# A change to a kernel

A Trainium2 kernel in raw Bass. Each change is traced through the code before it is run; then its result is given, and at the end why.

## The inputs

From the reference program:

~~~python
kernel_name = 'mk_xattn_ffn_d1_seqx_r8_7d802f'
~~~

The reference program's inputs, by name, type and shape:

~~~text
x: float32 [8, 56, 128]
ctx_768: float32 [8, 1500, 96]
L0_xattn_Wq: float32 [128, 512]
L0_xattn_Wk: float32 [96, 512]
L0_xattn_Wv: float32 [96, 512]
L0_xattn_Wout: float32 [512, 128]
L0_xattn_bout: float32 [128]
L0_ffn_clip_x: float32 [1]
L0_ffn_clip_down: float32 [1]
L0_ffn_w_gate: float32 [352, 128]
L0_ffn_w_up: float32 [352, 128]
L0_ffn_w_down: float32 [128, 352]
~~~

## The kernel

This version passes the check below. Parts that the changes do not touch are left out, as marked.

~~~python
import concourse.bass as bass
from concourse import mybir
from contextlib import ExitStack
F32 = mybir.dt.float32
F32R = mybir.dt.float32r
BF16 = mybir.dt.bfloat16
ACT = mybir.ActivationFunctionType
ALU = mybir.AluOpType
AX = mybir.AxisListType
B, S, D = 8, 56, 128
M, C = 1500, 96
H, DH = 8, 64
F = 352
KT = 125
T = M // KT
HQ = H * S
G = 4
GQ = HQ // G
MC = 500
NM = M // MC
CHUNKS = G * NM
PAIRS = B // 2
TOK = 2 * S
ALLTOK = B * S
LAG = 3
RING = 4
SCALE = DH ** -0.5
EPS = 1e-5
QMAX = 127.0
ROUND = 1.5 * 2.0 ** 23
FT = [(0, 128), (128, 128), (256, 96)]
def program(nc, x_d, ctxT_d, ctx_d, wqT_d, wkT_d, wvT_d, wout_d, bout_d, clipx_d, clipd_d,
            wg_d, wu_d, wd_d, out_d):
    stack = ExitStack()
    with stack:
        def sb(name, shape, dt=F32):
            return stack.enter_context(nc.sbuf_tensor(name, shape, dt))
        def ps(name, cols=512, dt=F32):
            return stack.enter_context(nc.psum_tensor(name, [128, cols], dt))
        def sem(name):
            return stack.enter_context(nc.semaphore(name))
        ident = sb("ident", [128, 128])
# ... lines 43 to 45 left out
        wqk = sb("wqk", [D, H, C])
        wvo = sb("wvo", [C, H, D])
        bout = sb("bout", [TOK, D])
        clips = sb("clips", [128, 2])
        sig127 = sb("sig127", [128, 2])
        x_in = sb("x_in", [TOK, PAIRS, D])
        xb = sb("xb", [TOK, PAIRS, D])
# ... lines 53 to 59 left out
        xnT = sb("xnT", [D, ALLTOK])
        x1_now = sb("x1_now", [TOK, D])
        x1 = sb("x1", [TOK, PAIRS, D])
        xh = sb("xh", [TOK, PAIRS, D])
        stats2, mv2 = sb("stats2", [TOK, 6]), sb("mv2", [TOK, 2])
        veps2, rstd2, nt2 = sb("veps2", [TOK, 1]), sb("rstd2", [TOK, 1]), sb("nt2", [TOK, 1])
        q_hi = sb("q_hi", [C, B, HQ], F32R)
        q_lo = sb("q_lo", [C, B, HQ], F32R)
        q_now = [sb(f"q_now{p}", [C + 1, HQ], F32R) for p in range(2)]
# ... lines 69 to 75 left out
        maxima = [sb(f"maxima{p}", [GQ, G]) for p in range(2)]
# ... lines 77 to 79 left out
        den_t = sb("den_t", [32, HQ])
        inv_t = sb("inv_t", [C, HQ // 32])
        inv = sb("inv", [C, HQ])
        attn = sb("attn", [C, H, 2, S])
# ... lines 84 to 92 left out
        wscale, winv = sb("wscale", [128, 7]), sb("winv", [128, 7])
        xmax = sb("xmax", [TOK, PAIRS])
        xmax1 = sb("xmax1", [TOK, 1])
        xs = sb("xs", [128, 3])
        xscale = sb("xscale", [128, 6])
# ... lines 98 to 102 left out
        hmax = sb("hmax", [128, 3])
# ... lines 104 to 109 left out
        p_s = [ps(f"p_s{i}") for i in range(2)]
        p_m = ps("p_m", NM * 512)
        p_o = [ps(f"p_o{i}") for i in range(2)]
        p_x = ps("p_x")
        p_mb = [p_m[:, 512 * i:512 * i + 512] for i in range(NM)]
        q_banks = [p_s[0], p_s[1], p_o[0], p_o[1]]
        g_banks = [p_s[0], p_s[1], p_x]
        u_banks = p_mb
        names = """x_loaded qk_loaded vo_loaded bias_loaded ffn_loaded ident_made consts_made
            ln_step pow_made xn_made xnT_made xnT_copied wqk_made wqk_copied wvo_made wvo_copied
            q_made q_hi_made q_lo_made ones_made q_copied
            ctxT_hi_made ctxT_lo_made ctx_hi_made ctx_lo_made
            max_scored chunk_max_made max_made scored exp_made lo_made pv_done norm_step attn_made
            projected x1_made ln2_step veps2_made pow2_made xh_made
            w_step w_step2 warm_made w_quantised wT_made wT_copied clip_exp clip_step
            xhT_made xhT_copied xmax_step xmax_spread x_quantised gate_made up_made silu_made h_step
            hmax_ready hmax_spread h_step2 q_full_made last_attn_made x1T_made x1T_copied h_quantised y_made y_step out_stored act_warm""".split()
        sems = {n: sem(n) for n in names}
        s = type("Sems", (), sems)
        ctxT_loaded = [sem(f"ctxT_loaded{p}") for p in range(2)]
        ctx_loaded = [sem(f"ctx_loaded{p}") for p in range(2)]
        max_moved = [sem(f"max_moved{p}") for p in range(2)]
        block = stack.enter_context(nc.Block())
        def batches(eng, batch):
            batch(0, 0, 0, True, False)
            with eng.Fori(1, PAIRS) as i:
                batch(2 * i - 1, 1, i - 1, False, False)
                batch(2 * i, 0, i, False, False)
            batch(B - 1, 1, PAIRS - 1, False, True)
        @block.sync
        def _(sp):
            def load_ctx(b, par, half):
                sp.dma_start(ctxT_in[par][:, :], ctxT_d[bass.ds(b, 1), :, :].rearrange("o c m -> (o c) m"))\
                    .then_inc(ctxT_loaded[par], 16)
                sp.dma_start(ctx_in[par][:, :, :].rearrange("k t c -> k (t c)"),
                             ctx_d[bass.ds(b, 1), :, :].rearrange("o k n -> (o k) n"))\
                    .then_inc(ctx_loaded[par], 16)
            def move_max(b, par):
                for g in range(G):
                    sp.wait_ge(s.max_made, G * b + g + 1)
                    sp.dma_start(q_now[par][C:C + 1, g * GQ:(g + 1) * GQ].bitcast(F32),
                                 maxima[par][:, g:g + 1]).then_inc(max_moved[par], 16)
            sp.dma_start(x_in[:, :, :], x_d).then_inc(s.x_loaded, 16)
            sp.dma_start(wqT[:, :, :], wqT_d).then_inc(s.qk_loaded, 16)
            load_ctx(0, 0, 0)
            sp.wait_ge(s.qk_loaded, 32)
            load_ctx(1, 1, 0)
            sp.dma_start(wg[:, 0:2, :], wg_d[0:256, :].rearrange("(t p) h -> p t h", p=128)).then_inc(s.ffn_loaded, 16)
            sp.dma_start(wg[0:96, 2, :], wg_d[256:F, :]).then_inc(s.ffn_loaded, 16)
            sp.dma_start(wu[:, 0:2, :], wu_d[0:256, :].rearrange("(t p) h -> p t h", p=128)).then_inc(s.ffn_loaded, 16)
            sp.dma_start(wu[0:96, 2, :], wu_d[256:F, :]).then_inc(s.ffn_loaded, 16)
            sp.dma_start(wd[:, :], wd_d).then_inc(s.ffn_loaded, 16)
            move_max(0, 0)
            def load_second_next(b, par, half):
                sp.wait_ge(s.ctxT_lo_made, b + 1)
                sp.wait_ge(s.ctx_lo_made, b + 1)
                load_ctx(b + 2, par, half)
            load_second_next(0, 0, 0)
            move_max(1, 1)
# ... lines 169 to 180 left out
        def _(pool):
            pool.memset(ident[:, :], 0.0).then_inc(s.ident_made, 1)
            pool.wait_ge(s.ident_made, 1)
            pool.memset(minus_half[:, :], -0.5).then_inc(s.consts_made, 1)
# ... lines 185 to 187 left out
            pool.wait_ge(s.ident_made, 2)
            pool.tensor_copy(ident16[:, :], ident[:, :]).then_inc(s.ident_made, 1)
            pool.wait_ge(s.ident_made, 3)
            pool.wait_ge(s.ln_step, 3)
# ... lines 192 to 198 left out
            for h in range(H):
                pool.wait_ge(s.q_full_made, h + 1)
                pool.tensor_tensor(q_lo[:, :, h * S:(h + 1) * S],
                                   e_full[0:C, h % RING, :].rearrange("p (b i) -> p b i", i=S),
                                   q_hi[:, :, h * S:(h + 1) * S], ALU.subtract).then_inc(s.q_lo_made, 1)
            def batch(b, par, half, first, last):
                for t in range(T):
                    n = T * b + t
                    k = t % RING
                    pool.wait_ge(s.exp_made, 2 * n + 2)
                    pool.tensor_tensor(e_lo[:, k, :], e_full[:, k, :], e_hi[:, k, :], ALU.subtract)\
                        .then_inc(s.lo_made, 1)
                    if not first and not last and par == 0 and t == 10:
                        pool.wait_ge(s.veps2_made, half)
                        pool.tensor_tensor(rstd2[:, :], veps2[:, :], minus_half[:, 0:1], ALU.pow)\
                            .then_inc(s.pow2_made, 1)
            batches(pool, batch)
            pool.wait_ge(s.veps2_made, PAIRS)
            pool.tensor_tensor(rstd2[:, :], veps2[:, :], minus_half[:, 0:1], ALU.pow).then_inc(s.pow2_made, 1)
        @block.scalar
        def _(act):
            act.wait_ge(s.warm_made, 1)
            act.activation(warm[:, :], warm[:, :], ACT.Exp).then_inc(s.act_warm, 1)
            act.dma_start(wkT[:, :, :], wkT_d).then_inc(s.qk_loaded, 16)
            act.dma_start(clips[:, 0:1], clipx_d).then_inc(s.bias_loaded, 16)
            act.dma_start(clips[:, 1:2], clipd_d).then_inc(s.bias_loaded, 16)
            act.dma_start(bout[:, :], bout_d).then_inc(s.bias_loaded, 16)
            act.dma_start(wvT[:, :, :], wvT_d).then_inc(s.vo_loaded, 16)
            act.dma_start(wout[:, :, :], wout_d).then_inc(s.vo_loaded, 16)
            act.wait_ge(s.bias_loaded, 48)
            act.activation(sig127[:, :], clips[:, :], ACT.Exp, scale=-1.0).then_inc(s.clip_exp, 1)
            for k in range(2):
                act.wait_ge(s.wqk_made, k + 1)
                act.activation(wqk[:, 4 * k:4 * k + 4, :],
                               p_mb[k][:, 0:4 * C].rearrange("p (h c) -> p h c", c=C), ACT.Copy)\
                    .then_inc(s.wqk_copied, 1)
            act.wait_ge(s.xnT_made, 1)
            act.activation(xnT[:, :], p_x[:, 0:ALLTOK], ACT.Copy).then_inc(s.xnT_copied, 1)
            for h in range(H):
                q_psum = q_banks[h % 4][0:C, 0:ALLTOK]
                act.wait_ge(s.q_made, h + 1)
                act.activation(q_hi[:, :, h * S:(h + 1) * S], q_psum.rearrange("p (b i) -> p b i", i=S), ACT.Copy)\
                    .then_inc(s.q_hi_made, 1)
                if h >= RING:
                    act.wait_ge(s.q_lo_made, h - RING + 1)
                act.activation(e_full[0:C, h % RING, :], q_psum, ACT.Copy).then_inc(s.q_full_made, 1)
                if h % 2:
                    act.wait_ge(s.q_hi_made, h + 1)
                    cols = slice((h - 1) * S, (h + 1) * S)
                    act.activation(q_now[0][0:C, cols], q_hi[:, 0, cols], ACT.Copy).then_inc(s.q_copied, 1)
            def copy_q(b, par):
                act.activation(q_now[par][0:C, :], q_hi[:, bass.ds(b, 1), :].rearrange("c o n -> c (o n)"),
                               ACT.Copy).then_inc(s.q_copied, 1)
            def split_ctx_hi(b, par, half, part):
                if part == 0:
                    act.wait_ge(ctx_loaded[par], 16 * half + 16)
                tiles = slice(part * 3, part * 3 + 3)
                act.activation(ctx_hi[par][:, tiles, 0:C], ctx_in[par][:, tiles, :], ACT.Copy)\
                    .then_inc(s.ctx_hi_made, 1)
            def batch(b, par, half, first, last):
                if not last:
                    copy_q(b + 1, 1 - par)
                for t in range(T):
                    n = T * b + t
                    k = t % RING
                    if first and t in (2, 6):
                        part = t // 4
                        act.wait_ge(s.wvo_made, part + 1)
                        act.activation(wvo[:, 4 * part:4 * part + 4, :],
                                       p_x[0:C, 0:4 * D].rearrange("p (h c) -> p h c", c=D), ACT.Copy)\
                            .then_inc(s.wvo_copied, 1)
                    if not last and t in (4, 6, 8, 10):
                        split_ctx_hi(b + 1, 1 - par, half + par, t // 2 - 2)
                    act.wait_ge(s.scored, n + 1)
                    if not (first and t < RING):
                        act.wait_ge(s.pv_done, n - RING + 1)
                    act.activation(e_hi[:, k, :], p_s[t % 2][0:KT, 0:HQ], ACT.Exp, scale=SCALE)\
                        .then_inc(s.exp_made, 1)
                    act.activation(e_full[:, k, :], p_s[t % 2][0:KT, 0:HQ], ACT.Exp, scale=SCALE)\
                        .then_inc(s.exp_made, 1)
            batches(act, batch)
            act.activation(warm[:, :], sig127[0:1, :], ACT.Silu).then_inc(s.act_warm, 1)
            act.wait_ge(s.xhT_made, 1)
            act.activation(xhT[:, :], p_s[1][:, 0:ALLTOK], ACT.Copy).then_inc(s.xhT_copied, 1)
            act.wait_ge(s.x1T_made, 1)
            act.activation(x1T[:, :], p_s[0][:, 0:ALLTOK], ACT.Copy).then_inc(s.x1T_copied, 1)
            act.wait_ge(s.xmax_step, 5)
            for f, (f0, fn) in enumerate(FT):
                act.wait_ge(s.gate_made, f + 1)
                act.activation(silu[0:fn, f, :], g_banks[f][0:fn, 0:ALLTOK], ACT.Silu,
                               scale=xscale[0:fn, f:f + 1]).then_inc(s.silu_made, 1)
        @block.vector
        def _(dve):
            dve.memset(warm[:, :], 0.0).then_inc(s.warm_made, 1)
            dve.memset(wmax[:, :], 1.0).then_inc(s.w_step, 1)
            dve.wait_ge(s.x_loaded, 16)
            for p in range(PAIRS):
# ... lines 296 to 301 left out
            dve.wait_ge(s.ln_step, 2)
            dve.tensor_scalar(veps[:, :], mv[:, :, 1], EPS, None, ALU.add).then_inc(s.ln_step, 1)
            dve.wait_ge(s.ln_step, 3)
            dve.wait_ge(s.pow_made, 1)
            newton(dve, rstd[:, :], nt[:, :], veps[:, :], s.ln_step, 3)
            for p in range(PAIRS):
                dve.tensor_scalar(xn[:, p, :], x_in[:, p, :], mv[:, p, 0:1], rstd[:, p:p + 1],
                                  ALU.subtract, ALU.mult).then_inc(s.xn_made, 1)
            def split_ctxT_hi(b, par, half, first=False):
                dve.wait_ge(ctxT_loaded[par], 16 * half + 16)
                if not first:
                    dve.wait_ge(s.scored, T * (b - 1))
                dve.tensor_copy(ctxT_hi[par][0:C, :], ctxT_in[par][:, :]).then_inc(s.ctxT_hi_made, 1)
            def split_ctxT_lo(b, par):
                dve.wait_ge(s.ctxT_hi_made, b + 1)
                dve.tensor_tensor(ctxT_lo[par][:, :], ctxT_in[par][:, :], ctxT_hi[par][0:C, :], ALU.subtract)\
                    .then_inc(s.ctxT_lo_made, 1)
            def split_ctx_lo(b, par):
                dve.wait_ge(s.ctx_hi_made, 4 * (b + 1))
                dve.tensor_tensor(ctx_lo[par][:, :, :], ctx_in[par][:, :, :], ctx_hi[par][:, :, 0:C],
                                  ALU.subtract).then_inc(s.ctx_lo_made, 1)
            def chunk(b, c):
                dve.wait_ge(s.max_scored, CHUNKS * b + c + 1)
                dve.reduce_max(chunk_max[:, c // NM, c % NM:c % NM + 1], p_mb[c % NM][0:GQ, 0:MC], AX.X)\
                    .then_inc(s.chunk_max_made, 1)
            def group(b, par, g):
                dve.wait_ge(s.chunk_max_made, CHUNKS * b + NM * g + NM)
                dve.reduce_max(maxima[par][:, g:g + 1], chunk_max[:, g, :], AX.X).then_inc(s.max_made, 1)
            split_ctxT_hi(0, 0, 0, True)
            for c in range(CHUNKS):
                chunk(0, c)
                if c >= NM and c % NM == 0:
                    group(0, 0, c // NM - 1)
            group(0, 0, G - 1)
            split_ctxT_lo(0, 0)
            dve.wait_ge(ctx_loaded[0], 16)
            dve.tensor_copy(ctx_hi[0][:, :, 0:C], ctx_in[0][:, :, :]).then_inc(s.ctx_hi_made, 4)
            split_ctx_lo(0, 0)
            def normalise(b, par, step):
                done = 5 * b
                if step == 0:
                    dve.wait_ge(s.pv_done, T * b + T)
                    dve.transpose(den_t[:, :], p_o[par][C:128, 0:HQ]).then_inc(s.norm_step, 1)
                elif step == 1:
                    dve.wait_ge(s.norm_step, done + 1)
                    dve.reciprocal(inv_t[0:32, :], den_t[:, :].rearrange("p (k j) -> p k j", j=32)[:, :, 0])\
                        .then_inc(s.norm_step, 1)
                elif step == 2:
                    dve.wait_ge(s.norm_step, done + 2)
                    dve.tensor_copy(inv_t[32:64, :], inv_t[0:32, :]).then_inc(s.norm_step, 1)
                    dve.tensor_copy(inv_t[64:96, :], inv_t[0:32, :]).then_inc(s.norm_step, 1)
                elif step == 3:
                    dve.wait_ge(s.norm_step, done + 4)
                    dve.transpose(inv[:, :], inv_t[:, :].unsqueeze(2).to_broadcast([C, HQ // 32, 32]))\
                        .then_inc(s.norm_step, 1)
                else:
                    dve.wait_ge(s.norm_step, done + 5)
                    dve.tensor_tensor(attn[:, :, par, :], p_o[par][0:C, 0:HQ].rearrange("p (h i) -> p h i", i=S),
                                      inv[:, :].rearrange("p (h i) -> p h i", i=S), ALU.mult)\
                        .then_inc(s.attn_made, 1)
            def normalise_last():
                base, par = 5 * (B - 1), 1
                dve.wait_ge(s.pv_done, T * B)
                for half in range(2):
                    cols = slice(half * (HQ // 2), (half + 1) * (HQ // 2))
                    blocks = slice(half * (HQ // 64), (half + 1) * (HQ // 64))
                    heads = slice(half * (H // 2), (half + 1) * (H // 2))
                    dve.transpose(den_t[:, cols], p_o[par][C:128, cols]).then_inc(s.norm_step, 1)
                    dve.wait_ge(s.norm_step, base + 1)
                    dve.reciprocal(inv_t[0:32, blocks],
                                   den_t[:, cols].rearrange("p (k j) -> p k j", j=32)[:, :, 0]).then_inc(s.norm_step, 1)
                    dve.wait_ge(s.norm_step, base + 2)
                    dve.tensor_copy(inv_t[32:64, blocks], inv_t[0:32, blocks]).then_inc(s.norm_step, 1)
                    dve.tensor_copy(inv_t[64:96, blocks], inv_t[0:32, blocks]).then_inc(s.norm_step, 1)
                    dve.wait_ge(s.norm_step, base + 4)
                    dve.transpose(inv[:, cols], inv_t[:, blocks].unsqueeze(2).to_broadcast([C, HQ // 64, 32]))\
                        .then_inc(s.norm_step, 1)
                    dve.wait_ge(s.norm_step, base + 5)
                    dve.tensor_tensor(attn[:, heads, par, :], p_o[par][0:C, cols].rearrange("p (h i) -> p h i", i=S),
                                      inv[:, cols].rearrange("p (h i) -> p h i", i=S), ALU.mult)\
                        .then_inc(s.last_attn_made, 1)
                    base += 5
            def residual(p, step):
                if step == 0:
                    dve.wait_ge(s.projected, p + 1)
                    dve.tensor_tensor(x1_now[:, :], p_x[0:TOK, 0:D],
                                      xb[:, bass.ds(p, 1), :].rearrange("t o n -> t (o n)"), ALU.add)\
                        .then_inc(s.x1_made, 1)
                elif step == 1:
                    dve.wait_ge(s.x1_made, p + 1)
                    dve.bn_stats(stats2[:, :], x1_now[:, :]).then_inc(s.ln2_step, 1)
                elif step == 2:
                    dve.wait_ge(s.ln2_step, 6 * p + 1)
                    dve.tensor_scalar(x1[:, bass.ds(p, 1), :].rearrange("t o n -> t (o n)"), x1_now[:, :],
                                      1.0, None, ALU.mult)
                    dve.bn_aggr(mv2[:, :], stats2[:, :]).then_inc(s.ln2_step, 1)
                else:
                    dve.wait_ge(s.ln2_step, 6 * p + 2)
                    dve.tensor_scalar(veps2[:, :], mv2[:, 1:2], EPS, None, ALU.add).then_inc(s.veps2_made, 1)
            def layernorm2(p):
                dve.wait_ge(s.pow2_made, p + 1)
                newton(dve, rstd2[:, :], nt2[:, :], veps2[:, :], s.ln2_step, 6 * p + 2)
                dve.tensor_scalar(xh[:, bass.ds(p, 1), :].rearrange("t o n -> t (o n)"), x1_now[:, :],
                                  mv2[:, 0:1], rstd2[:, :], ALU.subtract, ALU.mult).then_inc(s.xh_made, 1)
            dve.memset(hmax[:, :], 0.0).then_inc(s.attn_made, 1)
            dve.wait_ge(s.bias_loaded, 48)
            dve.tensor_tensor(xb[:, :, :], x_in[:, :, :],
                              bout[:, :].unsqueeze(1).to_broadcast([TOK, PAIRS, D]), ALU.add)
            dve.wait_ge(s.clip_exp, 1)
            dve.tensor_scalar(sig127[:, :], sig127[:, :], 1.0, QMAX, ALU.add, ALU.mult).then_inc(s.clip_step, 1)
            dve.wait_ge(s.clip_step, 1)
            dve.reciprocal(sig127[:, :], sig127[:, :]).then_inc(s.clip_step, 1)
            def quantise_weights():
                dve.wait_ge(s.ffn_loaded, 80)
                for k, w in ((0, wg), (3, wu)):
                    dve.reduce_max(wmax[:, k:k + 2], w[:, 0:2, :], AX.X, apply_absolute_value=True)
                    dve.reduce_max(wmax[0:96, k + 2:k + 3], w[0:96, 2, :], AX.X, apply_absolute_value=True)
                dve.reduce_max(wmax[:, 6:7], wd[:, :], AX.X, apply_absolute_value=True).then_inc(s.w_step, 1)
                dve.wait_ge(s.w_step, 2)
                dve.tensor_scalar(wscale[:, :], wmax[:, :], 1.0 / QMAX, None, ALU.mult).then_inc(s.w_step, 1)
                dve.wait_ge(s.w_step, 3)
                dve.reciprocal(winv[:, :], wscale[:, :]).then_inc(s.w_step, 1)
                dve.wait_ge(s.w_step, 4)
                jobs = [(w[0:fn, f, :], q[0:fn, f, :], winv[0:fn, k + f:k + f + 1], slice((k + f) * D, (k + f + 1) * D))
                        for k, w, q in ((0, wg, wg_q), (3, wu, wu_q)) for f, (_, fn) in enumerate(FT)]
                jobs += [(wd[:, :], wd_q[:, :], winv[:, 6:7], slice(6 * D, 6 * D + F))]
                for w, q, r, cols in jobs:
                    dve.tensor_scalar(wt1[0:w.shape[0], cols], w, r, ROUND, ALU.mult, ALU.add).then_inc(s.w_step, 1)
                for n, (w, q, r, cols) in enumerate(jobs):
                    fn = w.shape[0]
                    dve.wait_ge(s.w_step, 5 + n)
                    dve.tensor_scalar(wt2[0:fn, cols], wt1[0:fn, cols], ROUND, QMAX, ALU.subtract, ALU.min)\
                        .then_inc(s.w_step2, 1)
                for n, (w, q, r, cols) in enumerate(jobs):
                    dve.wait_ge(s.w_step2, 1 + n)
                    dve.tensor_scalar(q, wt2[0:w.shape[0], cols], -QMAX - 1, None, ALU.max)\
                        .then_inc(s.w_quantised, 1)
            def copy_weights():
                src = p_x[:, :].bitcast(BF16)
                for k, dst in enumerate((wgT[:, :], wuT[:, :], wdT[:, :, :])):
                    dve.wait_ge(s.wT_made, k + 1)
                    if k < 2:
                        dve.tensor_copy(dst, src[:, 0:F]).then_inc(s.wT_copied, 1)
                    else:
                        dve.tensor_copy(dst[:, 0:2, :], src[:, 0:2 * D].rearrange("p (f n) -> p f n", n=D))
                        dve.tensor_copy(dst[0:96, 2, :], src[0:96, 2 * D:3 * D]).then_inc(s.wT_copied, 1)
            def batch(b, par, half, first, last):
                nxt, nhalf = b + 1, half + par
                if last:
                    for step in range(5):
                        normalise(b - 1, 1 - par, step)
                    quantise_weights()
                    copy_weights()
                    return
                split_ctxT_hi(nxt, 1 - par, nhalf, first)
                for c in range(CHUNKS):
                    chunk(nxt, c)
                    if not first and 2 <= c <= 6:
                        normalise(b - 1, 1 - par, c - 2)
                    if not first and par == 0 and 8 <= c:
                        residual(half - 1, c - 8)
                    if c >= NM and c % NM == 0:
                        group(nxt, 1 - par, c // NM - 1)
                group(nxt, 1 - par, G - 1)
                split_ctxT_lo(nxt, 1 - par)
                if not first and par == 0:
                    layernorm2(half - 1)
                split_ctx_lo(nxt, 1 - par)
            batches(dve, batch)
            dve.reduce_max(xmax[:, 0:3], xh[:, 0:3, :], AX.X, apply_absolute_value=True)
            normalise_last()
            for step in range(4):
                residual(PAIRS - 1, step)
            layernorm2(PAIRS - 1)
            dve.wait_ge(s.xh_made, PAIRS)
            dve.reduce_max(xmax[:, 3:4], xh[:, 3, :], AX.X, apply_absolute_value=True).then_inc(s.xmax_step, 1)
            dve.wait_ge(s.xmax_step, 1)
            dve.reduce_max(xmax1[:, :], xmax[:, :], AX.X).then_inc(s.xmax_step, 1)
            dve.wait_ge(s.xmax_spread, 1)
            dve.reduce_max(xs[:, 0:1], p_mb[0][:, 0:TOK], AX.X).then_inc(s.xmax_step, 1)
            dve.wait_ge(s.xmax_step, 3)
            dve.tensor_scalar(xs[:, 1:2], xs[:, 0:1], sig127[:, 0:1], None, ALU.mult).then_inc(s.xmax_step, 1)
            dve.wait_ge(s.xmax_step, 4)
            dve.reciprocal(xs[:, 2:3], xs[:, 1:2])
            dve.tensor_scalar(xscale[:, :], wscale[:, 0:6], xs[:, 1:2], None, ALU.mult).then_inc(s.xmax_step, 1)
            dve.wait_ge(s.xmax_step, 5)
            dve.wait_ge(s.xhT_copied, 1)
            dve.tensor_scalar(xt1[:, :], xhT[:, :], xs[:, 2:3], ROUND, ALU.mult, ALU.add).then_inc(s.xmax_step, 1)
            dve.wait_ge(s.xmax_step, 6)
            dve.tensor_scalar(xt2[:, :], xt1[:, :], ROUND, QMAX, ALU.subtract, ALU.min).then_inc(s.xmax_step, 1)
            dve.wait_ge(s.xmax_step, 7)
            dve.tensor_scalar(xq[:, :], xt2[:, :], -QMAX - 1, None, ALU.max).then_inc(s.x_quantised, 1)
            for f, (_, fn) in enumerate(FT):
                dve.wait_ge(s.up_made, f + 1)
                dve.wait_ge(s.silu_made, f + 1)
                dve.scalar_tensor_tensor(hh[0:fn, f, :], u_banks[f][0:fn, 0:ALLTOK], xscale[0:fn, 3 + f:4 + f],
                                         silu[0:fn, f, :], ALU.mult, ALU.mult).then_inc(s.h_step, 1)
                dve.wait_ge(s.h_step, f + 1)
                last = dve.reduce_max(hmax[0:fn, f:f + 1], hh[0:fn, f, :], AX.X, apply_absolute_value=True)
            last.then_inc(s.h_step, 1)
            dve.wait_ge(s.h_step, 4)
            dve.reduce_max(hmax1[:, :], hmax[:, :], AX.X).then_inc(s.hmax_ready, 1)
            dve.wait_ge(s.hmax_spread, 1)
            dve.reduce_max(hs[:, 0:1], p_o[0][:, 0:128], AX.X).then_inc(s.h_step, 1)
            dve.wait_ge(s.h_step, 5)
            dve.tensor_scalar(hs[:, 1:2], hs[:, 0:1], sig127[:, 1:2], None, ALU.mult).then_inc(s.h_step, 1)
            dve.wait_ge(s.h_step, 6)
            dve.reciprocal(hs[:, 2:3], hs[:, 1:2]).then_inc(s.h_step, 1)
            dve.wait_ge(s.h_step, 7)
            for k, (fn, tiles) in enumerate(((128, slice(0, 2)), (96, slice(2, 3)))):
                dve.tensor_scalar(ht1[0:fn, tiles, :], hh[0:fn, tiles, :], hs[0:fn, 2:3], ROUND, ALU.mult, ALU.add)\
                    .then_inc(s.h_step, 1)
            dve.tensor_tensor(hs[:, 0:1], hs[:, 1:2], wscale[:, 6:7], ALU.mult).then_inc(s.y_step, 1)
            for k, (fn, tiles) in enumerate(((128, slice(0, 2)), (96, slice(2, 3)))):
# ... lines 516 to 527 left out
        def _(pe):
# ... lines 529 to 541 left out
            def max_chunk(b, par, c, first=False):
                g, k = c // NM, c % NM
                if c == 0:
                    pe.wait_ge(s.ctxT_hi_made, b + 1)
                if first or c == 0:
                    pe.wait_ge(s.q_copied, g + 1 if first else b + G)
                if not (first and c < NM):
                    pe.wait_ge(s.chunk_max_made, CHUNKS * b + c - NM + 1)
                pe.matmul(p_mb[k][0:GQ, 0:MC], q_now[par][0:C, g * GQ:(g + 1) * GQ],
                          ctxT_hi[par][0:C, k * MC:(k + 1) * MC], start=True, stop=True).then_inc(s.max_scored, 1)
# ... lines 552 to 564 left out
            def weighted(b, par, t, early=False):
                n = T * b + t
                k = t % RING
                if t == 0:
                    pe.wait_ge(s.ctx_lo_made, b + 1)
                    if not early:
                        pe.wait_ge(s.attn_made, b)
                pe.wait_ge(s.exp_made, 2 * n + 1)
                pe.matmul(p_o[par][:, 0:HQ], ctx_hi[par][:, t, :], e_hi[:, k, :], start=(t == 0), stop=False,
                          skip_group_check=True)
                pe.matmul(p_o[par][0:C, 0:HQ], ctx_lo[par][:, t, :], e_hi[:, k, :], start=False, stop=False,
                          skip_group_check=True)
                pe.wait_ge(s.lo_made, n + 1)
                pe.matmul(p_o[par][:, 0:HQ], ctx_hi[par][:, t, :], e_lo[:, k, :], start=False, stop=(t == T - 1),
                          skip_group_check=True).then_inc(s.pv_done, 1)
            def project(p, static=False):
                pe.wait_ge(s.attn_made, 2 * p + 3)
                for h in range(H):
                    last = pe.matmul(p_x[0:TOK, 0:D], attn[:, h, :, :].rearrange("c b i -> c (b i)"), wvo[:, h, :],
                                     start=(h == 0), stop=(h == H - 1))
                last.then_inc(s.projected, 1)
            def project_last(p):
                for h in range(H):
                    pe.wait_ge(s.last_attn_made, 1 + h // 4)
                    last = pe.matmul(p_x[0:TOK, 0:D], attn[:, h, :, :].rearrange("c b i -> c (b i)"), wvo[:, h, :],
                                     start=(h == 0), stop=(h == H - 1))
                last.then_inc(s.projected, 1)
            def weights_vo(k):
                if k == 0:
                    pe.wait_ge(s.vo_loaded, 32)
                else:
                    pe.wait_ge(s.wvo_copied, k)
                for j in range(4):
                    last = pe.matmul(p_x[0:C, j * D:(j + 1) * D], wvT[:, 4 * k + j, :], wout[:, 4 * k + j, :],
                                     start=True, stop=True)
                last.then_inc(s.wvo_made, 1)
            def transpose_weights(k):
                if k == 0:
                    pe.wait_ge(s.w_quantised, 7)
                else:
                    pe.wait_ge(s.wT_copied, k)
                o = p_x[:, :].bitcast(BF16)
                for f, (f0, fn) in enumerate(FT):
                    if k < 2:
                        last = pe.transpose(o[:, f0:f0 + fn], (wg_q, wu_q)[k][0:fn, f, :], ident16[0:fn, 0:fn])
                    else:
                        last = pe.transpose(o[0:fn, f * D:(f + 1) * D], wd_q[:, f0:f0 + fn], ident16[:, :])
                last.then_inc(s.wT_made, 1)
            def query(h):
                if h >= 4:
                    pe.wait_ge(s.q_full_made, h - 3)
                pe.matmul(q_banks[h % 4][0:C, 0:ALLTOK], wqk[:, h, :], xnT[:, :], start=True, stop=True)\
                    .then_inc(s.q_made, 1)
            for h in range(3):
                query(h)
            for g in range(G):
                for h in (2 * g + 3, 2 * g + 4):
                    if h < H:
                        query(h)
                for k in range(NM):
                    max_chunk(0, 0, NM * g + k, first=True)
            pe.wait_ge(s.q_lo_made, H)
            pe.wait_ge(s.ones_made, 4)
            def batch(b, par, half, first, last):
                for t in range(T):
                    scores(b, par, half, t, first)
                    if not last and 1 <= t <= 8:
                        for c in range(3 * t // 2 - 1, 3 * (t + 1) // 2 - 1):
                            max_chunk(b + 1, 1 - par, c)
                    if not first and par == 0 and t == 6:
                        project(half - 1)
                    if first and t in (1, 5):
                        weights_vo(t // 4)
                    if last and t in (9, 10, 11):
                        transpose_weights(t - 9)
                    if t >= LAG:
                        weighted(b, par, t - LAG, early=first)
                    elif not first:
                        weighted(b - 1, 1 - par, T - LAG + t)
            batch(0, 0, 0, True, False)
            with pe.Fori(1, PAIRS) as i:
                batch(2 * i - 1, 1, i - 1, False, False)
                batch(2 * i, 0, i, False, False)
            batch(B - 1, 1, PAIRS - 1, False, True)
            for t in range(T - LAG, T):
                weighted(B - 1, 1, t)
            project_last(PAIRS - 1)
            for p in range(PAIRS):
                pe.wait_ge(s.xh_made, p + 1)
                last = pe.transpose(p_s[1][:, p * TOK:(p + 1) * TOK], xh[:, p, :], ident[0:TOK, 0:TOK])
            last.then_inc(s.xhT_made, 1)
            pe.wait_ge(s.xmax_step, 2)
            pe.matmul(p_mb[0][:, 0:TOK], xmax1[:, 0:1].to_broadcast([TOK, 128]), ident[0:TOK, 0:TOK],
                      start=True, stop=True).then_inc(s.xmax_spread, 1)
            for p in range(PAIRS):
                last = pe.transpose(p_s[0][:, p * TOK:(p + 1) * TOK], x1[:, p, :], ident[0:TOK, 0:TOK])
            last.then_inc(s.x1T_made, 1)
            pe.wait_ge(s.x1T_copied, 1)
            pe.wait_ge(s.x_quantised, 1)
            for f, (f0, fn) in enumerate(FT):
                pe.matmul(g_banks[f][0:fn, 0:ALLTOK], wgT[:, f0:f0 + fn], xq[:, :], start=True, stop=True)\
                    .then_inc(s.gate_made, 1)
                pe.matmul(u_banks[f][0:fn, 0:ALLTOK], wuT[:, f0:f0 + fn], xq[:, :], start=True, stop=True)\
                    .then_inc(s.up_made, 1)
            pe.wait_ge(s.hmax_ready, 1)
            pe.matmul(p_o[0][:, 0:128], hmax1[:, 0:1].to_broadcast([128, 128]), ident[:, :],
                      start=True, stop=True).then_inc(s.hmax_spread, 1)
            pe.wait_ge(s.h_quantised, 2)
            for f, (f0, fn) in enumerate(FT):
                last = pe.matmul(p_o[1][:, 0:ALLTOK], wdT[0:fn, f, :], hq[0:fn, f, :], start=(f == 0), stop=(f == 2))
            last.then_inc(s.y_made, 1)
def newton(dve, r, t, v, step, n):
    dve.tensor_tensor(t, r, r, ALU.mult).then_inc(step, 1)
    dve.wait_ge(step, n + 1)
    dve.tensor_tensor(t, t, v, ALU.mult).then_inc(step, 1)
    dve.wait_ge(step, n + 2)
    dve.tensor_scalar(t, t, -0.5, 1.5, ALU.mult, ALU.add).then_inc(step, 1)
    dve.wait_ge(step, n + 3)
    dve.tensor_tensor(r, r, t, ALU.mult).then_inc(step, 1)
    dve.wait_ge(step, n + 4)
def kernel(x, ctx_768, L0_xattn_Wq, L0_xattn_Wk, L0_xattn_Wv, L0_xattn_Wout, L0_xattn_bout,
# ... lines 686 to 706 left out
    args = [nc.dram_tensor(k, v.shape, mybir.dt.from_np(v.dtype), kind="ExternalInput").ap() for k, v in arrays.items()]
    out = nc.dram_tensor("out_d", (D, ALLTOK), F32, kind="ExternalOutput").ap()
# ... lines 709 to 713 left out
~~~

## The check

Each version is built for the chip and then run in the instruction-level simulator with its race detector on. The run must end, and the outputs must be finite and agree with the reference within bounds. A version can fail by a data race, a semaphore race, a deadlock, NaN or inf, wrong values, a read of memory that it has not written, or a refusal by the build. The simulator fills memory that was never written with NaN and refuses most reads of bytes that still belong to an earlier tile.

## Change 1, to the kernel above

~~~diff
--- before.py
+++ after.py
@@ -23,6 +23,7 @@
 TOK = 2 * S
 ALLTOK = B * S
 LAG = 3
+CTX_STEPS = (4, 6, 7, 9)
 RING = 4
 SCALE = DH ** -0.5
 EPS = 1e-5
@@ -121,8 +122,8 @@
             ctxT_hi_made ctxT_lo_made ctx_hi_made ctx_lo_made
             max_scored chunk_max_made max_made scored exp_made lo_made pv_done norm_step attn_made
             projected x1_made ln2_step veps2_made pow2_made xh_made
-            w_step w_step2 warm_made w_quantised wT_made wT_copied clip_exp clip_step
-            xhT_made xhT_copied xmax_step xmax_spread x_quantised gate_made up_made silu_made h_step
+            w_step w_step2 warm_made first_q_made row_made w_quantised wT_made wT_copied clip_exp clip_step
+            xhT_made xhT_copied xmax_step xmax3_step xscale_made xmax_spread x_quantised gate_made up_made silu_made h_step
             hmax_ready hmax_spread h_step2 q_full_made last_attn_made x1T_made x1T_copied h_quantised y_made y_step out_stored act_warm""".split()
         sems = {n: sem(n) for n in names}
         s = type("Sems", (), sems)
@@ -159,7 +160,6 @@
             sp.dma_start(wu[:, 0:2, :], wu_d[0:256, :].rearrange("(t p) h -> p t h", p=128)).then_inc(s.ffn_loaded, 16)
             sp.dma_start(wu[0:96, 2, :], wu_d[256:F, :]).then_inc(s.ffn_loaded, 16)
             sp.dma_start(wd[:, :], wd_d).then_inc(s.ffn_loaded, 16)
-            move_max(0, 0)
             def load_second_next(b, par, half):
                 sp.wait_ge(s.ctxT_lo_made, b + 1)
                 sp.wait_ge(s.ctx_lo_made, b + 1)
@@ -208,7 +208,7 @@
                     pool.wait_ge(s.exp_made, 2 * n + 2)
                     pool.tensor_tensor(e_lo[:, k, :], e_full[:, k, :], e_hi[:, k, :], ALU.subtract)\
                         .then_inc(s.lo_made, 1)
-                    if not first and not last and par == 0 and t == 10:
+                    if not first and not last and par == 0 and t == 8:
                         pool.wait_ge(s.veps2_made, half)
                         pool.tensor_tensor(rstd2[:, :], veps2[:, :], minus_half[:, 0:1], ALU.pow)\
                             .then_inc(s.pow2_made, 1)
@@ -234,6 +234,10 @@
                     .then_inc(s.wqk_copied, 1)
             act.wait_ge(s.xnT_made, 1)
             act.activation(xnT[:, :], p_x[:, 0:ALLTOK], ACT.Copy).then_inc(s.xnT_copied, 1)
+            for g in range(G):
+                act.wait_ge(s.first_q_made, g + 1)
+                act.activation(q_now[0][0:C, g * GQ:(g + 1) * GQ], q_banks[g][0:C, 0:GQ], ACT.Copy)\
+                    .then_inc(s.q_copied, 1)
             for h in range(H):
                 q_psum = q_banks[h % 4][0:C, 0:ALLTOK]
                 act.wait_ge(s.q_made, h + 1)
@@ -242,10 +246,9 @@
                 if h >= RING:
                     act.wait_ge(s.q_lo_made, h - RING + 1)
                 act.activation(e_full[0:C, h % RING, :], q_psum, ACT.Copy).then_inc(s.q_full_made, 1)
-                if h % 2:
-                    act.wait_ge(s.q_hi_made, h + 1)
-                    cols = slice((h - 1) * S, (h + 1) * S)
-                    act.activation(q_now[0][0:C, cols], q_hi[:, 0, cols], ACT.Copy).then_inc(s.q_copied, 1)
+            act.wait_ge(s.q_hi_made, H)
+            act.wait_ge(s.row_made, 1)
+            act.activation(q_now[0][C:C + 1, :], p_x[C:C + 1, 0:HQ], ACT.Copy).then_inc(max_moved[0], 16 * G)
             def copy_q(b, par):
                 act.activation(q_now[par][0:C, :], q_hi[:, bass.ds(b, 1), :].rearrange("c o n -> c (o n)"),
                                ACT.Copy).then_inc(s.q_copied, 1)
@@ -267,8 +270,8 @@
                         act.activation(wvo[:, 4 * part:4 * part + 4, :],
                                        p_x[0:C, 0:4 * D].rearrange("p (h c) -> p h c", c=D), ACT.Copy)\
                             .then_inc(s.wvo_copied, 1)
-                    if not last and t in (4, 6, 8, 10):
-                        split_ctx_hi(b + 1, 1 - par, half + par, t // 2 - 2)
+                    if not last and t in CTX_STEPS:
+                        split_ctx_hi(b + 1, 1 - par, half + par, CTX_STEPS.index(t))
                     act.wait_ge(s.scored, n + 1)
                     if not (first and t < RING):
                         act.wait_ge(s.pv_done, n - RING + 1)
@@ -282,7 +285,7 @@
             act.activation(xhT[:, :], p_s[1][:, 0:ALLTOK], ACT.Copy).then_inc(s.xhT_copied, 1)
             act.wait_ge(s.x1T_made, 1)
             act.activation(x1T[:, :], p_s[0][:, 0:ALLTOK], ACT.Copy).then_inc(s.x1T_copied, 1)
-            act.wait_ge(s.xmax_step, 5)
+            act.wait_ge(s.xscale_made, 1)
             for f, (f0, fn) in enumerate(FT):
                 act.wait_ge(s.gate_made, f + 1)
                 act.activation(silu[0:fn, f, :], g_banks[f][0:fn, 0:ALLTOK], ACT.Silu,
@@ -328,6 +331,14 @@
                 dve.wait_ge(s.chunk_max_made, CHUNKS * b + NM * g + NM)
                 dve.reduce_max(maxima[par][:, g:g + 1], chunk_max[:, g, :], AX.X).then_inc(s.max_made, 1)
             split_ctxT_hi(0, 0, 0, True)
+            dve.memset(hmax[:, :], 0.0).then_inc(s.attn_made, 1)
+            dve.wait_ge(s.bias_loaded, 48)
+            dve.tensor_tensor(xb[:, :, :], x_in[:, :, :],
+                              bout[:, :].unsqueeze(1).to_broadcast([TOK, PAIRS, D]), ALU.add)
+            dve.wait_ge(s.clip_exp, 1)
+            dve.tensor_scalar(sig127[:, :], sig127[:, :], 1.0, QMAX, ALU.add, ALU.mult).then_inc(s.clip_step, 1)
+            dve.wait_ge(s.clip_step, 1)
+            dve.reciprocal(sig127[:, :], sig127[:, :]).then_inc(s.clip_step, 1)
             for c in range(CHUNKS):
                 chunk(0, c)
                 if c >= NM and c % NM == 0:
@@ -360,27 +371,19 @@
                                       inv[:, :].rearrange("p (h i) -> p h i", i=S), ALU.mult)\
                         .then_inc(s.attn_made, 1)
             def normalise_last():
-                base, par = 5 * (B - 1), 1
-                dve.wait_ge(s.pv_done, T * B)
-                for half in range(2):
-                    cols = slice(half * (HQ // 2), (half + 1) * (HQ // 2))
-                    blocks = slice(half * (HQ // 64), (half + 1) * (HQ // 64))
-                    heads = slice(half * (H // 2), (half + 1) * (H // 2))
-                    dve.transpose(den_t[:, cols], p_o[par][C:128, cols]).then_inc(s.norm_step, 1)
-                    dve.wait_ge(s.norm_step, base + 1)
-                    dve.reciprocal(inv_t[0:32, blocks],
-                                   den_t[:, cols].rearrange("p (k j) -> p k j", j=32)[:, :, 0]).then_inc(s.norm_step, 1)
-                    dve.wait_ge(s.norm_step, base + 2)
-                    dve.tensor_copy(inv_t[32:64, blocks], inv_t[0:32, blocks]).then_inc(s.norm_step, 1)
-                    dve.tensor_copy(inv_t[64:96, blocks], inv_t[0:32, blocks]).then_inc(s.norm_step, 1)
-                    dve.wait_ge(s.norm_step, base + 4)
+                for step in range(3):
+                    normalise(B - 1, 1, step)
+                dve.wait_ge(s.norm_step, 5 * (B - 1) + 4)
+                halves = [(slice(k * (HQ // 2), (k + 1) * (HQ // 2)), slice(k * (HQ // 64), (k + 1) * (HQ // 64)),
+                           slice(k * (H // 2), (k + 1) * (H // 2))) for k in range(2)]
+                for cols, blocks, _ in halves:
                     dve.transpose(inv[:, cols], inv_t[:, blocks].unsqueeze(2).to_broadcast([C, HQ // 64, 32]))\
                         .then_inc(s.norm_step, 1)
-                    dve.wait_ge(s.norm_step, base + 5)
-                    dve.tensor_tensor(attn[:, heads, par, :], p_o[par][0:C, cols].rearrange("p (h i) -> p h i", i=S),
+                for k, (cols, _, heads) in enumerate(halves):
+                    dve.wait_ge(s.norm_step, 5 * B + k)
+                    dve.tensor_tensor(attn[:, heads, 1, :], p_o[1][0:C, cols].rearrange("p (h i) -> p h i", i=S),
                                       inv[:, cols].rearrange("p (h i) -> p h i", i=S), ALU.mult)\
                         .then_inc(s.last_attn_made, 1)
-                    base += 5
             def residual(p, step):
                 if step == 0:
                     dve.wait_ge(s.projected, p + 1)
@@ -403,14 +406,6 @@
                 newton(dve, rstd2[:, :], nt2[:, :], veps2[:, :], s.ln2_step, 6 * p + 2)
                 dve.tensor_scalar(xh[:, bass.ds(p, 1), :].rearrange("t o n -> t (o n)"), x1_now[:, :],
                                   mv2[:, 0:1], rstd2[:, :], ALU.subtract, ALU.mult).then_inc(s.xh_made, 1)
-            dve.memset(hmax[:, :], 0.0).then_inc(s.attn_made, 1)
-            dve.wait_ge(s.bias_loaded, 48)
-            dve.tensor_tensor(xb[:, :, :], x_in[:, :, :],
-                              bout[:, :].unsqueeze(1).to_broadcast([TOK, PAIRS, D]), ALU.add)
-            dve.wait_ge(s.clip_exp, 1)
-            dve.tensor_scalar(sig127[:, :], sig127[:, :], 1.0, QMAX, ALU.add, ALU.mult).then_inc(s.clip_step, 1)
-            dve.wait_ge(s.clip_step, 1)
-            dve.reciprocal(sig127[:, :], sig127[:, :]).then_inc(s.clip_step, 1)
             def quantise_weights():
                 dve.wait_ge(s.ffn_loaded, 80)
                 for k, w in ((0, wg), (3, wu)):
@@ -464,32 +459,37 @@
                         group(nxt, 1 - par, c // NM - 1)
                 group(nxt, 1 - par, G - 1)
                 split_ctxT_lo(nxt, 1 - par)
+                split_ctx_lo(nxt, 1 - par)
                 if not first and par == 0:
                     layernorm2(half - 1)
-                split_ctx_lo(nxt, 1 - par)
             batches(dve, batch)
-            dve.reduce_max(xmax[:, 0:3], xh[:, 0:3, :], AX.X, apply_absolute_value=True)
+            dve.reduce_max(xmax[:, 0:3], xh[:, 0:3, :], AX.X, apply_absolute_value=True).then_inc(s.xmax3_step, 1)
+            dve.wait_ge(s.xmax3_step, 1)
+            dve.reduce_max(xmax[:, 2:3], xmax[:, 0:3], AX.X).then_inc(s.xmax_step, 1)
             normalise_last()
             for step in range(4):
                 residual(PAIRS - 1, step)
-            layernorm2(PAIRS - 1)
-            dve.wait_ge(s.xh_made, PAIRS)
-            dve.reduce_max(xmax[:, 3:4], xh[:, 3, :], AX.X, apply_absolute_value=True).then_inc(s.xmax_step, 1)
-            dve.wait_ge(s.xmax_step, 1)
-            dve.reduce_max(xmax1[:, :], xmax[:, :], AX.X).then_inc(s.xmax_step, 1)
+            dve.wait_ge(s.ln2_step, 6 * PAIRS - 4)
+            dve.tensor_scalar(x1_now[:, :], x1_now[:, :], mv2[:, 0:1], None, ALU.subtract).then_inc(s.xmax_step, 1)
+            dve.wait_ge(s.xmax_step, 2)
+            dve.reduce_max(xmax1[:, :], x1_now[:, :], AX.X, apply_absolute_value=True).then_inc(s.xmax_step, 1)
+            dve.wait_ge(s.pow2_made, PAIRS)
+            newton(dve, rstd2[:, :], nt2[:, :], veps2[:, :], s.ln2_step, 6 * (PAIRS - 1) + 2)
+            dve.tensor_tensor(xmax[:, 3:4], xmax1[:, :], rstd2[:, :], ALU.mult).then_inc(s.xmax_step, 1)
+            dve.tensor_scalar(xh[:, PAIRS - 1, :], x1_now[:, :], rstd2[:, :], None, ALU.mult).then_inc(s.xh_made, 1)
             dve.wait_ge(s.xmax_spread, 1)
-            dve.reduce_max(xs[:, 0:1], p_mb[0][:, 0:TOK], AX.X).then_inc(s.xmax_step, 1)
-            dve.wait_ge(s.xmax_step, 3)
+            dve.reduce_max(xs[:, 0:1], p_mb[0][:, 0:2 * TOK], AX.X).then_inc(s.xmax_step, 1)
+            dve.wait_ge(s.xmax_step, 5)
             dve.tensor_scalar(xs[:, 1:2], xs[:, 0:1], sig127[:, 0:1], None, ALU.mult).then_inc(s.xmax_step, 1)
-            dve.wait_ge(s.xmax_step, 4)
-            dve.reciprocal(xs[:, 2:3], xs[:, 1:2])
-            dve.tensor_scalar(xscale[:, :], wscale[:, 0:6], xs[:, 1:2], None, ALU.mult).then_inc(s.xmax_step, 1)
-            dve.wait_ge(s.xmax_step, 5)
+            dve.wait_ge(s.xmax_step, 6)
+            dve.reciprocal(xs[:, 2:3], xs[:, 1:2]).then_inc(s.xmax_step, 1)
+            dve.tensor_scalar(xscale[:, :], wscale[:, 0:6], xs[:, 1:2], None, ALU.mult).then_inc(s.xscale_made, 1)
+            dve.wait_ge(s.xmax_step, 7)
             dve.wait_ge(s.xhT_copied, 1)
             dve.tensor_scalar(xt1[:, :], xhT[:, :], xs[:, 2:3], ROUND, ALU.mult, ALU.add).then_inc(s.xmax_step, 1)
-            dve.wait_ge(s.xmax_step, 6)
+            dve.wait_ge(s.xmax_step, 8)
             dve.tensor_scalar(xt2[:, :], xt1[:, :], ROUND, QMAX, ALU.subtract, ALU.min).then_inc(s.xmax_step, 1)
-            dve.wait_ge(s.xmax_step, 7)
+            dve.wait_ge(s.xmax_step, 9)
             dve.tensor_scalar(xq[:, :], xt2[:, :], -QMAX - 1, None, ALU.max).then_inc(s.x_quantised, 1)
             for f, (_, fn) in enumerate(FT):
                 dve.wait_ge(s.up_made, f + 1)
@@ -611,18 +611,26 @@
                         last = pe.transpose(o[0:fn, f * D:(f + 1) * D], wd_q[:, f0:f0 + fn], ident16[:, :])
                 last.then_inc(s.wT_made, 1)
             def query(h):
-                if h >= 4:
+                if h < 4:
+                    pe.wait_ge(s.q_copied, h + 1)
+                else:
                     pe.wait_ge(s.q_full_made, h - 3)
                 pe.matmul(q_banks[h % 4][0:C, 0:ALLTOK], wqk[:, h, :], xnT[:, :], start=True, stop=True)\
                     .then_inc(s.q_made, 1)
-            for h in range(3):
-                query(h)
+            for h in range(H):
+                last = pe.matmul(q_banks[h // 2][0:C, (h % 2) * S:(h % 2 + 1) * S], wqk[:, h, :], xnT[:, 0:S], start=True, stop=True)
+                if h % 2:
+                    last.then_inc(s.first_q_made, 1)
             for g in range(G):
-                for h in (2 * g + 3, 2 * g + 4):
-                    if h < H:
-                        query(h)
                 for k in range(NM):
                     max_chunk(0, 0, NM * g + k, first=True)
+                query(2 * g)
+                query(2 * g + 1)
+            pe.wait_ge(s.max_made, G)
+            for g in range(G):
+                last = pe.matmul(p_x[C:C + 1, g * GQ:(g + 1) * GQ], maxima[0][:, g:g + 1], ident[0:GQ, 0:GQ],
+                                 start=True, stop=True)
+            last.then_inc(s.row_made, 1)
             pe.wait_ge(s.q_lo_made, H)
             pe.wait_ge(s.ones_made, 4)
             def batch(b, par, half, first, last):
@@ -648,17 +656,22 @@
             batch(B - 1, 1, PAIRS - 1, False, True)
             for t in range(T - LAG, T):
                 weighted(B - 1, 1, t)
+            pe.wait_ge(s.xh_made, PAIRS - 1)
+            for p in range(PAIRS - 1):
+                pe.transpose(p_s[1][:, p * TOK:(p + 1) * TOK], xh[:, p, :], ident[0:TOK, 0:TOK])
+                pe.transpose(p_s[0][:, p * TOK:(p + 1) * TOK], x1[:, p, :], ident[0:TOK, 0:TOK])
+            pe.wait_ge(s.xmax_step, 1)
+            pe.matmul(p_mb[0][:, 0:TOK], xmax[:, 2:3].to_broadcast([TOK, 128]), ident[0:TOK, 0:TOK],
+                      start=True, stop=True)
             project_last(PAIRS - 1)
-            for p in range(PAIRS):
-                pe.wait_ge(s.xh_made, p + 1)
-                last = pe.transpose(p_s[1][:, p * TOK:(p + 1) * TOK], xh[:, p, :], ident[0:TOK, 0:TOK])
-            last.then_inc(s.xhT_made, 1)
-            pe.wait_ge(s.xmax_step, 2)
-            pe.matmul(p_mb[0][:, 0:TOK], xmax1[:, 0:1].to_broadcast([TOK, 128]), ident[0:TOK, 0:TOK],
+            pe.wait_ge(s.xmax_step, 4)
+            pe.matmul(p_mb[0][:, TOK:2 * TOK], xmax[:, 3:4].to_broadcast([TOK, 128]), ident[0:TOK, 0:TOK],
                       start=True, stop=True).then_inc(s.xmax_spread, 1)
-            for p in range(PAIRS):
-                last = pe.transpose(p_s[0][:, p * TOK:(p + 1) * TOK], x1[:, p, :], ident[0:TOK, 0:TOK])
-            last.then_inc(s.x1T_made, 1)
+            pe.wait_ge(s.xh_made, PAIRS)
+            pe.transpose(p_s[1][:, (PAIRS - 1) * TOK:PAIRS * TOK], xh[:, PAIRS - 1, :], ident[0:TOK, 0:TOK])\
+                .then_inc(s.xhT_made, 1)
+            pe.transpose(p_s[0][:, (PAIRS - 1) * TOK:PAIRS * TOK], x1[:, PAIRS - 1, :], ident[0:TOK, 0:TOK])\
+                .then_inc(s.x1T_made, 1)
             pe.wait_ge(s.x1T_copied, 1)
             pe.wait_ge(s.x_quantised, 1)
             for f, (f0, fn) in enumerate(FT):
~~~

### Trace

1. Hunks in order, no judgement.
   - `CTX_STEPS = (4, 6, 7, 9)` is added.
   - Semaphores `first_q_made`, `row_made`, `xmax3_step`, `xscale_made` are added.
   - SP: `move_max(0, 0)` is removed.
   - Pool: the `pow` on `rstd2` moves from t 10 to t 8.
   - ACT: four copies `q_banks[g]` to `q_now[0]`; the odd-h copies go; a copy `p_x[C:C+1]` to row C of `q_now[0]` increments `max_moved[0]` by 64.
   - ACT: the ctx_hi steps move; the silu wait becomes `xscale_made`.
   - DVE: the hmax memset, `xb` and `sig127` move before `chunk(0, c)`.
   - DVE: `normalise_last` is rewritten; `split_ctx_lo` goes before `layernorm2`; the xmax tail is rewritten and renumbered.
   - PE: first-batch query matmuls, query order, row matmuls into `p_x`, and the tail transposes and spreads are changed.

2. First-batch queries. For h=0..7 the output is `q_banks[h // 2][0:C, (h % 2)*56 : +56]` from `xnT[:, 0:S]`. The old copy took `q_hi[:, 0, cols]`, which is b=0 of "(b i)", hence tokens 0..55, the same columns. Bank g then holds heads 2g and 2g+1 in columns 0:112, and ACT puts them at `g*GQ`. Does the second `start=True` in the bank harm the first? It clears bits, not data, and neither head accumulates, so no. ACT waits `first_q_made` g+1, raised on the odd head; matmuls complete in order.

3. Reuse of those banks. `query(0..3)` wait `q_copied` 1..4, which are exactly the reads of banks 0..3. `query(4)` waits `q_full_made` 1, after both ACT reads of bank 0; `query(7)` waits 4. The waits that guard `wqk` and `xnT` before the first query are left out (lines 529-541). Heads 4..7 of `wqk` are now read earlier. ACT issues both `wqk` copies before the `xnT` copy and its queue is strict FIFO, so a wait on `xnT_copied` or `wqk_copied` 2 would cover them; which one stands there is not printed.

4. Counts of `q_copied`: four from the first copies, then one per `copy_q`. `max_chunk(0)` waits g+1 = 1..4, and batch 1 waits b+G = 5, met by `copy_q(1, 1)`. The removed odd-h wait on `q_hi_made` has a successor, `act.wait_ge(s.q_hi_made, H)`, before `copy_q`.

5. Is there a cycle at start? PE max_chunk needs DVE chunk. DVE now first waits `bias_loaded` 48 and `clip_exp` 1, both produced by ACT and its DMAs before any PE wait in ACT. `query(4)` needs ACT h=0; ACT h=4 needs `q_lo_made` 1, from Pool after `q_full_made` 1. ACT waits `row_made` only after h=7, and PE raises it after `max_made` 4, which needs the twelve chunks. PE has issued all of these and the queries by then. No cycle.

6. Row matmul. lhsT `maxima[0][:, g:g+1]` is [112,1] and rhs is ident [112,112], so the output is 1 x 112 at partition 96 of `p_x`; four of them fill columns 0:448 = HQ. Is output partition 96 legal? The Trainium skill's tensor engine page gives column tiles starting at 0/32/64/96. The operands are fp32 SBUF tiles. The page does say quadrant 3 of an `xbus_sel` choice is unsupported, but it also lists that field as moved off LDW/MM on trn2 and measures 4x4 tiling. This leaves a small doubt only.

7. Who else touches `p_x` then? ACT's xnT read preceded the queries. The next write is `weights_vo(0)` at t=1, on partitions 0..95. It follows `scores(0)`, whose wait on `max_moved[0]` is in left-out lines; in any case row 96 is in another quadrant than 0..95. No bytes overlap. ACT reads row 96, which all four matmuls wrote.

8. `max_moved[0]` receives 16*G = 64 in one increment, what four DMAs gave before. For batch 2, SP adds four times 16. Can the two sources mix? SP's batch-2 move waits `max_made` 9, reached through max_chunk(2), issued by PE after scores of batch 0. So if scores wait for 64 (left out) that value comes from ACT alone. The Trainium skill's DMA page asks that a DMA semaphore be dedicated and 0 at first DMA use; here it is 64 at its first DMA. Whether anything enforces that is not shown, and the arithmetic is consistent. This stays a risk.

9. `maxima[0]` is overwritten by `group(2, 0, g)` after `max_scored` of batch 2. PE issues those matmuls after the row matmuls, so the read is over. The F32R rounding of the row changes only the per-query shift, which cancels between numerator and denominator.

10. Pool at t=8 waits `veps2_made`, which DVE raises at chunk c=11. PE issues max_chunk 11 at t=8 (`range(11, 12)`), after `scores(8)` and before `weighted(5)`. Does reaching it need Pool past t=8? It needs chunk 8 (`chunk_max_made`), `project` at t=6, and printed weighted steps up to t=4 with `lo_made` up to t=4. Pool has given these. No deadlock on printed lines.

11. ctx_hi steps. The first is still t=4, after exp of t=3, which waited `pv_done` >= T*b, so the old batch's reads of `ctx_hi[1-par]` are over. The parts index 0..3 in order. `split_ctx_lo` waits 4*(b+1), met at t=9. `layernorm2` after it waits `pow2_made` from Pool t=8. `x1_now` and `rstd2` are not rewritten before the next pair.

12. `normalise_last`: `norm_step` is 35 after batch 6. Steps 0..2 take it to 36, 37, 39, and the wait is 39. The two transposes give 40 and 41, and the waits are 5*8+k = 40, 41. `last_attn_made` reaches 1 and 2 as `project_last` expects.

13. DVE tail. `xmax_step` goes: 1 folded xmax, 2 centred `x1_now`, 3 `xmax1`, 4 product, 5 xs0, 6 xs1, 7 reciprocal, 8 xt1, 9 xt2. The waits 2, 5, 6, 7, 8, 9 match. `ln2_step` 6*4-4 = 20 is bn_aggr of pair 3 (18+2), and x1 was copied before the in-place subtract. Is `xmax1` read without a wait on 3? Newton's last wait, `ln2_step` 24, is on a later DVE instruction of the FIFO queue, so the reduce is finished; `quantise_weights` orders its first reduces in this manner. The maximum of |x-mean| times positive rstd equals the maximum of |xh|, so the values agree.

14. PE tail. Are `p_s[0]` and `p_s[1]` free? `weighted(7, 11)` waited `lo_made` 96, raised after `exp_made` 192, so both exp reads are over. `xh` and `x1` of pairs 0..2 are covered by `xh_made` 3. `p_mb[0]` is last read by chunk 9 of batch 7 on DVE, before `xmax_step` 1. Columns 0:112 and 112:224 are both written before `xmax_spread`. PE waits 1 before `project_last`, and DVE raises it before `normalise_last`. DVE writes `xmax[:, 3:4]` and PE reads column 2: disjoint bytes.

15. Gate and up matmuls wait `x1T_copied` and `x_quantised`. These cover ACT's two transposed reads and DVE's read of `p_mb[0]`. Silu's `xscale` is covered by `xscale_made`.

16. No fault was found. The riskiest new access is ACT's read of row 96 of `p_x`, closed by `act.wait_ge(s.row_made, 1)`, together with the shared `max_moved[0]` and the partition-96 output. The forecast is a pass.

Verdict before the run: it passes the check (chance of passing: 83 in 100).

### Result

The version passed the check.

## Why change 1 passed

A near version failed with a data race:

~~~text
RaceCondition: Single-core race (core 0)
READ(q_hi) without proper synchronization with prior op WRITE(q_hi) which is Activation instruction #24, but this READ is only synchronized with Activation instructions through #23.
Prior Instruction I-497 : ACT Activation wait:S[q_made]>=5 out=[dt.float32r@q_hi_set+224:[[3584, 96], [448, 8], [1, 56]]] in=[dt.float32@p_s0_set:[[512, 96], [1, 448]], 0, 1, 0] func=ActivationFunctionType.Copy  update:S[q_hi_made]++1
Current Instruction I-514 : ACT Activation out=[dt.float32r@q_now1_set:[[448, 96], [1, 448]]] in=[dt.float32r@q_hi_set+448:[[3584, 96], [1, 448]], 0, 1, 0] func=ActivationFunctionType.Copy  update:S[q_copied]++1
~~~

From that version to this one:

~~~diff
--- before.py
+++ after.py
@@ -247,4 +247,5 @@
                     act.wait_ge(s.q_lo_made, h - RING + 1)
                 act.activation(e_full[0:C, h % RING, :], q_psum, ACT.Copy).then_inc(s.q_full_made, 1)
+            act.wait_ge(s.q_hi_made, H)
             act.wait_ge(s.row_made, 1)
             act.activation(q_now[0][C:C + 1, :], p_x[C:C + 1, 0:HQ], ACT.Copy).then_inc(max_moved[0], 16 * G)
~~~

The easiest break is ACT reading its own output. `copy_q(1, 1)` reads `q_hi[:, 1, :]`, all eight heads, into `q_now[1]`. Before the change, the odd-h wait on `q_hi_made`, last met with 8 at h=7, covered this. The change removes that block and puts `act.wait_ge(s.q_hi_made, H)` after the loop.

The near version lacks only that line. Its message pairs I-497, the `q_hi` write with `q_made` >= 5 (h=4), with I-514, the copy into `q_now1`. Its other waits reach only h=3. At h=7 ACT waits `q_lo_made` >= 4; Pool's fourth subtract waited `q_full_made` 4, the h=3 copy. `row_made` comes after `query(7)`, which waited `q_full_made` 4 as well. Heads 4 to 7 stay uncovered, and the message names the first of them.

The deciding rule is the message's: a same-engine read needs synchronization with the write, whatever the queue order. The Trainium skill's VectorE page agrees that a same-engine read-after-write is unsafe without a semaphore. It measured neighbouring DVE ops, and found one intervening DVE op removes the stale read. In the near version the h=7 `e_full` copy and the row copy stand between, so harm on a chip is unclear and not run.

The trace in hindsight. The forecast was right. Step 4 decided it: it matched the removed odd-h wait with `act.wait_ge(s.q_hi_made, H)` before `copy_q`. It did not count which heads other waits cover, and step 16 ranked `row_made` and `max_moved[0]` as riskier.



Steps 3, 7, 8 and 10 rest partly on left-out lines: the waits before the first query and those inside `scores`. The pass settles for the check the partition-96 output of step 6, the mixed increments of step 8 and the order at start of step 5. On a chip these were not run.

To carry over. When a wait inside a loop is removed along with the copy it guarded, list every later same-engine read of the buffer and count which loop trips the remaining waits cover. Here they stopped at h=3 of 8 heads.
